# A change to a kernel

A Trainium2 kernel in Tile. Each change is traced through the code before it is run; then its result is given, and at the end why.

## The inputs

From the reference program:

~~~python
kernel_name = 'mk_gnn_resnorm_d1_gnn_128_8f17db'
def setup_inputs(seed: int = 0):
    np.random.seed(seed)
    _w = jnp.asarray
    def _rec_inputs():
        import jax
        import jax.numpy as jnp
        _gk = jax.random.key(seed)
        x = -0.0008691 + 1 * jax.random.normal(jax.random.fold_in(_gk, 1), (50000, 128), jnp.float32)
        _s = jax.random.randint(jax.random.fold_in(_gk, 2), (800000,), 0, 50000, jnp.int32)
        _d = jax.random.randint(jax.random.fold_in(_gk, 3), (800000,), 0, 50000, jnp.int32)
        _loop = jnp.arange(50000, dtype=jnp.int32)
        src = jnp.concatenate([_s, _d, _loop])
        dst = jnp.concatenate([_d, _s, _loop])
        _o = jnp.argsort(dst, stable=True)
        src = src[_o]
        dst = dst[_o]
        edge_type_2 = jax.random.randint(jax.random.fold_in(_gk, 12), (1650000,), 0, 2, jnp.int32)
        return x, src, dst, edge_type_2
    x, src, dst, edge_type_2 = _rec_inputs()
    def _L0_gnn_setup():
        import jax, jax.numpy as jnp
        import numpy as np
        IN_DIM = 128
        OUT_DIM = 128
        N_NODES = 10000
        N_EDGES = 640000
        key = jax.random.key(seed)
        ks = jax.random.split(key, 9)
        X = jax.random.normal(ks[0], (N_NODES, IN_DIM), dtype=jnp.float32)
        edge_index = jax.random.randint(ks[1], (2, N_EDGES), 0, N_NODES, dtype=jnp.int64)
        edge_types = jax.random.randint(ks[2], (N_EDGES,), 0, 2, dtype=jnp.int64)
        s = 1.0 / np.sqrt(IN_DIM)
        W_data = jax.random.uniform(ks[3], (OUT_DIM, IN_DIM), minval=-s, maxval=s, dtype=jnp.float32)
        b_data = jax.random.uniform(ks[4], (OUT_DIM,), minval=-s, maxval=s, dtype=jnp.float32)
        W_control = jax.random.uniform(ks[5], (OUT_DIM, IN_DIM), minval=-s, maxval=s, dtype=jnp.float32)
        b_control = jax.random.uniform(ks[6], (OUT_DIM,), minval=-s, maxval=s, dtype=jnp.float32)
        W_self = jax.random.uniform(ks[7], (OUT_DIM, IN_DIM), minval=-s, maxval=s, dtype=jnp.float32)
        b_self = jax.random.uniform(ks[8], (OUT_DIM,), minval=-s, maxval=s, dtype=jnp.float32)
        return {'X': X, 'edge_index': edge_index, 'edge_types': edge_types, 'W_data': W_data, 'b_data': b_data, 'W_control': W_control, 'b_control': b_control, 'W_self': W_self, 'b_self': b_self}
    _L0_gnn_all = _L0_gnn_setup()
    _L0_gnn_in = {k: v for k, v in _L0_gnn_all.items() if k in ('W_data', 'b_data', 'W_control', 'b_control', 'W_self', 'b_self', )}
    del _L0_gnn_all
    return {
        "x": x,
        "src": src,
        "dst": dst,
        "edge_type_2": edge_type_2,
        "L0_gnn_W_data": _L0_gnn_in["W_data"],
        "L0_gnn_b_data": _L0_gnn_in["b_data"],
        "L0_gnn_W_control": _L0_gnn_in["W_control"],
        "L0_gnn_b_control": _L0_gnn_in["b_control"],
        "L0_gnn_W_self": _L0_gnn_in["W_self"],
        "L0_gnn_b_self": _L0_gnn_in["b_self"],
    }
~~~

## The kernel

This version passes the check below. Parts that the changes do not touch are left out, as marked.

~~~python
import numpy as np
from contextlib import ExitStack
from itertools import zip_longest
import concourse.bacc as bacc
import concourse.bass as bass
import concourse.tile as tile
from concourse import mybir
from concourse._compat import with_exitstack
from concourse.bass_utils import run_bass_kernel_spmd
from concourse.masks import make_identity
F32 = mybir.dt.float32
BF16 = mybir.dt.bfloat16
# ... lines 13 to 23 left out
E = 1650000
P = 128
# ... lines 26 to 28 left out
R = 12
W = 60
Q = 2
PASS = 6
B = 112
C = R * Q
F = 46
LATE = 10
FX = LATE + F
TURNS = (12, 12)
S = sum(TURNS)
# ... lines 40 to 42 left out
R1 = R + 1
C1 = Q * R1
SIZES = [P] * R
SIZE = sum(SIZES)
CE = Q * SIZE
BE = CE + Q * (F + S)
NBLK = 2 + (E + LATE - CE) // BE
REST = E + LATE - CE - (NBLK - 2) * BE
REST_ROWS = [min(n, max(0, REST - q * SIZE - sum(SIZES[:r]))) for q in range(Q) for r, n in enumerate(SIZES)]
RCH = sum(n > 0 for n in REST_ROWS)
assert len(SIZES) == R and sum(REST_ROWS) == REST
GB = 10
GROUPS = -(-NBLK // GB)
GC = GB * C1
AHEAD = 2
SLOTS = 10
RAHEAD = 5
LOOP = 2048.0
# ... lines 61 to 63 left out
NCH = CPP * P
# ... lines 65 to 72 left out
TBL = GROUPS * GB
GS = GB * Q
PAD = 16
SPAN = 8
WIDE = SPAN * B
WG = -(-NBLK // SPAN)
CLAMPED = "it was clamped to this"
def plain(b):
    return b == 0 or b >= NBLK - 1
def row_bcast(ap, n=P):
    return bass.AP(tensor=ap.tensor, offset=ap.offset, ap=[[0, n], *ap.ap])
def straight(ctx, tc, c, x, x_t, edges_t, edges_f, src_x, dst_first, first_p, out):
    nc = tc.nc
# ... lines 86 to 97 stand in the diff
    idx0 = keep.tile([P, C1], I32, name="idx0")
    nc.sync.dma_start(idx0, edges_t[:, :C1])
# ... lines 100 to 110 stand in the diff
    nc.gpsimd.affine_select(out=below, in_=ones_b, pattern=[[1, P]], compare_op=ALU.is_gt, fill=0.0,
                            base=0, channel_multiplier=-1)
    nc.vector.tensor_copy(num_ps, num)
    rank_no = keep.tile([P, FX], F32, name="rank_no")
    nc.vector.tensor_scalar(rank_no, num[:, :FX], -LOOP - LATE, None, op0=ALU.add)
    nc.vector.tensor_copy(rank_no_ps, rank_no)
    node_no = keep.tile([Q * FX, 2 * P], F32, name="node_no")
    nc.gpsimd.iota(node_no, pattern=[[1, 2 * P]], base=1, channel_multiplier=0,
                   allow_small_or_imprecise_dtypes=True)
    to_row = keep.tile([P, 2, P], BF16, name="to_row")
    nc.vector.memset(to_row, 0.0)
# ... lines 122 to 124 left out
    for i, b in enumerate((c["b_data"], c["b_ctrl"], c["b_self"])):
        nc.scalar.dma_start(bias[i:i + 1, :], row_bcast(b, 1))
    ones_f = keep.tile([P, 1], F32, name="ones_f")
    nc.vector.memset(ones_f, 1.0)
    runs = keep.tile([P, 4, PAD + GS + 1], F32, name="runs")
    nc.vector.memset(runs, 0.0)
    fills_f = keep.tile([P, 1], F32, name="fills_f")
    nc.vector.memset(fills_f, float(F))
    last_f = keep.tile([P, 1], F32, name="last_f")
    nc.vector.memset(last_f, float(COLS - 1))
    row_of = keep.tile([GB, 2, GB], BF16, name="row_of")
# ... lines 136 to 141 stand in the diff
    most = keep.tile([P, GROUPS], F32, name="most")
    one_g = {}
    def load_edges(g):
        t = eds.tile([1, GB * X], I32, name="one_g")
        nc.sync.dma_start(t, src_x[None, g * GB * X:(g + 1) * GB * X])
        one_g[g] = t
        t = eds.tile([P, 3, GB, C1], I32, name="sdt", bufs=1)
        nc.sync.dma_start(t.rearrange("p m b c -> p (m b c)"), edges_t[:, g * 3 * GC:(g + 1) * 3 * GC])
        f = eds.tile([GB, 3, Q * FX], I32, name="sdt_f", bufs=1)
        nc.sync.dma_start(f.rearrange("b m f -> b (m f)"), edges_f[g * GB:(g + 1) * GB, :])
        loads[g] = {n: t[:, m] for m, n in enumerate("sdt")} | {n + "f": f[:, m] for m, n in enumerate("sdt")}
# ... lines 153 to 159 left out
    nc.vector.memset(base[:, NBLK - 1:, :], float(N - B))
    before = keep.tile([P, BL, 1], F32, name="before")
    nc.vector.tensor_scalar(before, base, -1.0, None, op0=ALU.add)
    begin = keep.tile([P, BL, Q], F32, name="begin")
    nc.vector.tensor_tensor(begin, first_i, base.to_broadcast([P, BL, Q]), op=ALU.subtract)
    nc.vector.tensor_scalar(begin, begin, 0.0, float(B - W), op0=ALU.max, op1=ALU.min)
    two_p = keep.tile([GB, 2, Q * GROUPS], I32, name="two_p")
    nc.sync.dma_start(two_p, first_p.rearrange("b (m g) -> b m g", m=2))
    base_p = keep.tile([GB, Q * GROUPS], F32, name="base_p")
    nc.vector.tensor_scalar(base_p, two_p[:, 1, :], 0.0, float(N - B), op0=ALU.max, op1=ALU.min)
    begin_p = keep.tile([GB, Q * GROUPS], F32, name="begin_p")
    nc.vector.tensor_tensor(begin_p, two_p[:, 0, :], base_p, op=ALU.subtract)
    nc.vector.tensor_scalar(begin_p, begin_p, 0.0, float(B - W), op0=ALU.max, op1=ALU.min)
    nc.vector.tensor_tensor(begin_p, begin_p, base_p, op=ALU.add)
    nc.vector.tensor_tensor(begin, begin, base.to_broadcast([P, BL, Q]), op=ALU.add)
# ... lines 175 to 180 left out
    shift = keep.tile([1, NBLK], F32, name="shift")
    def block_numbers():
        nc.vector.memset(bases_f, float(N - B))
        nc.vector.tensor_copy(bases_f[:, :NBLK], base[0:1, :NBLK, 0])
        nc.vector.tensor_scalar(wide, first_of_span[:, :, 0:1].to_broadcast([1, WG, SPAN]), float(N - WIDE), None, op0=ALU.min)
        nc.vector.tensor_tensor(within, first_of_span, wide, op=ALU.subtract)
        nc.vector.tensor_tensor(at_i[:, :NBLK, :Q], begin[0:1, :NBLK, :], base[0:1, :NBLK].to_broadcast([1, NBLK, Q]),
                                op=ALU.subtract)
        nc.vector.tensor_scalar(at_i[:, :, 3], within.rearrange("o w s -> o (w s)"), 0.0, float(WIDE - B), op0=ALU.max, op1=ALU.min)
        nc.vector.tensor_scalar(base_i[:, :, 0], wide[:, :, 0], 4.0, None, op0=ALU.mult)
        nc.vector.tensor_scalar(base_i[:, :, 1:1 + SPAN], first_of_span, float(ROW), None, op0=ALU.mult)
        nc.vector.memset(shift, 0.0)
        nc.vector.tensor_tensor(shift[:, 1:], base[0:1, 1:NBLK, 0], base[0:1, :NBLK - 1, 0], op=ALU.subtract)
        nc.vector.tensor_scalar(at_i[:, :NBLK, 2], shift, 0.0, float(B), op0=ALU.max, op1=ALU.min)
# ... lines 195 to 201 left out
    def columns_of(d, t, first, name):
        nz = eds.tile(list(d.shape), F32, name="nz" + name, bufs=1)
        one = ones_f[:d.shape[0], :, None] if len(d.shape) == 3 else ones_f[:d.shape[0], :]
        nc.vector.scalar_tensor_tensor(nz, t, 0.0, one.to_broadcast(list(d.shape)), op0=ALU.not_equal, op1=ALU.mult)
        rel = eds.tile(list(d.shape), F32, name="rel" + name, bufs=1)
        for r, a, f in first(rel, d):
            nc.vector.tensor_tensor(r, a, f, op=ALU.subtract)
        col = eds.tile(list(d.shape), F32, name="col" + name, bufs=1 if name else 2)
        nc.vector.scalar_tensor_tensor(col, nz, float(W), rel, op0=ALU.mult, op1=ALU.add)
        return col, rel, nz
    def check(d, rel, at, name):
        chk = eds.tile(list(d.shape), F32, name="chk" + name, bufs=1)
        nc.vector.scalar_tensor_tensor(chk, d, float(DST_PAD), rel, op0=ALU.is_lt, op1=ALU.mult)
        axes = AX.XY if len(d.shape) == 3 else AX.X
        nc.vector.tensor_reduce(at[0], chk, axes, ALU.min)
        nc.vector.tensor_reduce(at[1], chk, axes, ALU.max)
    def packed(src, col):
        lim = eds.tile(list(col.shape), F32, name="lim", bufs=1)
        nc.vector.scalar_tensor_tensor(lim, col, 0.0, last_f[:, :, None].to_broadcast(list(col.shape)),
                                       op0=ALU.max, op1=ALU.min)
# ... lines 222 to 227 stand in the diff
        steps = "p b (q r) -> p b q r"
        def first_of(rel, d):
            yield (rel.rearrange(steps, r=R1), d.rearrange(steps, r=R1),
                   first[:, :, :, None].to_broadcast([P, GB, Q, R1]))
        def first_of_f(rel, d):
# ... lines 233 to 248 stand in the diff
        check(a["df"], rel_f, [stats[:GB, 1, m, g:g + 1] for m in range(2)], "_f")
        v = packed(a["s"], col)
        v_f = eds.tile([GB, 3, Q * FX], BF16, name="v_f")
        hi = eds.tile([GB, Q * FX], I32, name="hi", bufs=1)
        nc.vector.tensor_single_scalar(hi, a["sf"], COLS.bit_length() - 1, op=ALU.logical_shift_right)
        with nc.allow_low_precision(reason="whole numbers below 256 times a power of two"):
            nc.vector.scalar_tensor_tensor(v_f[:, 0, :], col_f, 0.0, last_f[:GB].to_broadcast([GB, Q * FX]),
                                           op0=ALU.max, op1=ALU.min)
            nc.vector.scalar_tensor_tensor(v_f[:, 1, :], hi, -float(COLS), a["sf"], op0=ALU.mult, op1=ALU.add)
            nc.vector.scalar_tensor_tensor(v_f[:, 2, :], v_f[:, 1, :], -1.0, a["sf"], op0=ALU.mult, op1=ALU.add)
        cb = eds.tile([P, GB, C1], F32, name="cb")
# ... lines 260 to 267 stand in the diff
        nc.vector.scalar_tensor_tensor(up[:, 0, PAD + 1:], rank[:, :, R], -1.0, fills_f.to_broadcast([P, GS]),
                                       op0=ALU.mult, op1=ALU.add)
        if g == 0:
            nc.vector.memset(up[:, 0, PAD:PAD + 1 + at], 0.0)
        else:
            nc.vector.tensor_tensor(up[:, 0, PAD:PAD + 1], late_g[g - 1][:, GS:], late_g[g - 1][:, GS:], op=ALU.max)
        by, i = 1, 0
        while by <= GS:
            nc.vector.tensor_tensor(up[:, 1 - i, PAD:], up[:, i, PAD:], up[:, i, PAD - by:PAD + GS + 1 - by], op=ALU.add)
            by, i = 2 * by, 1 - i
        total = up[:, i, PAD:]
        least, by, i = up[:, i, :], 1, 0
        while by <= GS:
            nc.vector.tensor_tensor(low[:, i, PAD:], least[:, PAD:], least[:, PAD - by:PAD + GS + 1 - by], op=ALU.min)
            least, by, i = low[:, i, :], 2 * by, 1 - i
        late = eds.tile([P, GS + 1], F32, name="late")
# ... lines 284 to 287 left out
        else:
            nc.vector.memset(most[:, g:g + 1], 0.0)
        of_step = rk.rearrange("p b (q r) -> p (b q) r", r=R1)
        nc.vector.tensor_tensor(of_step, of_step, late[:, :GS, None].to_broadcast([P, GS, R1]), op=ALU.subtract)
        stay = eds.tile([P, GB, C1], F32, name="stay")
        nc.vector.scalar_tensor_tensor(stay, rk, F - LOOP, v, op0=ALU.is_ge, op1=ALU.mult)
        col_g[g], rk_g[g], stay_g[g], cb_g[g], vp_g[g] = col, rk, stay, cb, v_f
        if g == GROUPS - 1:
            idxs[NBLK - 1] = a["s"][:, NBLK - 1 - g * GB, :]
    def spread(b):
# ... lines 298 to 312 stand in the diff
                                rank_no_ps[:, None, :].to_broadcast([P, C1, FX]), op=ALU.is_equal)
        new = fil.tile([P, C1, FX], F32, name="new", bufs=1)
        nc.vector.tensor_tensor(new.rearrange("p (q r) f -> p q r f", r=R1), m.rearrange("p (q r) f -> p q r f", r=R1),
                                vf.rearrange("p (q f) -> p q f", f=FX)[:, :, None, :].to_broadcast([P, Q, R1, FX]),
                                op=ALU.mult)
        v = fil.tile([P, C1], F32, name="v_new")
        nc.vector.tensor_reduce(v, new, AX.X, ALU.add)
        vi = fil.tile([P, C1], I32, name="vi")
        nc.vector.tensor_tensor(vi, v, stay_g[g][:, i, :], op=ALU.add)
        idx = fil.tile([P, C1], I32, name="idx", bufs=RAHEAD + 2)
        nc.vector.tensor_single_scalar(idx, vi, COLS.bit_length() - 1, op=ALU.logical_shift_right)
        nc.vector.scalar_tensor_tensor(col_g[g][:, i, :], idx, -float(COLS), vi, op0=ALU.mult, op1=ALU.add)
        idxs[b] = idx
        old = fil.tile([P, C1, FX], F32, name="old", bufs=1)
        nc.vector.tensor_tensor(old, m, cb[:, :, None].to_broadcast([P, C1, FX]), op=ALU.mult)
        by = fil.tile([P, Q, FX], BF16, name="by")
        with nc.allow_low_precision(reason="whole numbers below 256, one of them not 0"):
            nc.vector.tensor_reduce(by, old.rearrange("p (q r) f -> p q f r", r=R1), AX.X, ALU.add)
        bys[b] = by
    def left_out_columns(b):
        if not plain(b):
            pc = sums_at[b % 2]
            nc.tensor.matmul(pc, bys.pop(b).rearrange("p q f -> p (q f)"), ones_b[:, 0:1], start=True, stop=True)
            pcs[b] = pc
    def left_out_matrix(b):
        if not plain(b):
            z = fil.tile([Q * FX, 2, P], BF16, name="z", bufs=RAHEAD + 1)
            at = fil.tile([Q * FX, 1], F32, name="at")
            nc.vector.tensor_copy(at, pcs.pop(b))
            nc.vector.tensor_scalar(z.rearrange("p t n -> p (t n)"), node_no, at, None, op0=ALU.is_equal)
            zs[b] = z
    def left_out_numbers(b):
        if not plain(b):
            z = zs.pop(b)
            pl = ps_l.tile([P, 3, P], F32, name="pl")
            nc.tensor.matmul(pl[:, :2, :].rearrange("p t n -> p (t n)"), ones_b[:Q * FX, :],
                             z.rearrange("p t n -> p (t n)"), start=True, stop=True)
            for t in range(2):
                nc.tensor.matmul(pl[:, 2, :], to_row[:Q * FX, t, :], z[:, t, :], start=t == 0, stop=t == 1)
            pls[b] = pl
    def left_out_rows(b):
        if not plain(b):
            rows = pls[b][:, :2, :B]
            nc.vector.tensor_tensor(rows, rows, xTs[b][:, None, :].to_broadcast([P, 2, B]), op=ALU.mult)
    def chunks_of(b, q):
        n = RCH if b == NBLK - 1 else C if b < NBLK else 0
        return range(q * R, max(q * R, min((q + 1) * R, n)))
    def column(k):
        return k // R * R1 + k % R
    def steps_of(b):
        return [q for q in range(Q) if len(chunks_of(b, q))]
    def passes_of(b):
        of = 2 if b == NBLK - 1 else PASS
        for p in range(C // of):
            q = p * of // R
            yield q, [k for k in chunks_of(b, q) if k // of == p]
# ... lines 369 to 372 left out
    out_bytes = out.rearrange("n d -> (n d)").bitcast(U8)
    wides, places = {}, {}
    def window(b):
        if b % SPAN:
            return
        n = min(SPAN, NBLK - b)
        w = b // SPAN
        _, regs = nc.values_load_multi_w_load_instructions(
            base_i[0:1, w, :1 + n], engines=[SP], min_val=0, max_val=(N - B) * ROW,
            skip_runtime_bounds_check_because=CLAMPED)
        for i in range(n):
            bases[b + i] = regs[1 + i]
        at = nc.s_assert_within(regs[0], 0, (N - WIDE) * 4, skip_runtime_bounds_check_because=CLAMPED)
        xw = stp.tile([P, WIDE], F32, name="xw")
        nc.sync.dma_start(xw.bitcast(U8), x_t_bytes[:, bass.ds(at, 4 * WIDE)])
        wides[w] = xw
    def positions(b):
        _, regs = nc.values_load_multi_w_load_instructions(
            at_i[0:1, b, :], engines=[DVE], min_val=0, max_val=WIDE - B, skip_runtime_bounds_check_because=CLAMPED)
        tops = [B - W] * Q + [B, WIDE - B]
        places[b] = [nc.s_assert_within(r, 0, top, skip_runtime_bounds_check_because=CLAMPED)
                     for r, top in zip(regs, tops)]
        xT = stp.tile([P, B], F32, name="xT", bufs=5)
        nc.vector.tensor_copy(xT, wides[b // SPAN][:, bass.ds(places[b][3], B)])
        xTs[b] = xT
    def onehot(b):
        g, i = divmod(b, GB)
        oh = ohp.tile([P, C1, 2 * W], F32, name="oh")
        nc.vector.tensor_tensor(oh, col_g[g][:, i, :, None].to_broadcast([P, C1, 2 * W]),
                                num_ps[:, None, :].to_broadcast([P, C1, 2 * W]), op=ALU.is_equal)
        ohs[b] = oh
    def counts(b):
        cnt = ohp.tile([P, Q, 2 * W], BF16, name="cnt")
        with nc.allow_low_precision(reason="whole numbers up to R1"):
            nc.vector.tensor_reduce(cnt, ohs[b].rearrange("p (q r) w -> p q w r", r=R1), AX.X, ALU.add)
        cnts[b] = cnt
    ROW_SLOTS = AHEAD + 2
# ... lines 410 to 412 left out
    def offsets(b):
        if not plain(b):
            g, i = divmod(b, GB)
            ats[b] = stp.tile([1, X], I32, name="at_x", bufs=AHEAD + 2)
            nc.vector.tensor_scalar(ats[b], one_g[g][:, i * X:(i + 1) * X], float(ROW), None, op0=ALU.mult)
    def part_of(n, part):
        return -(-n * part // (4 * LOADS)) * 4 if part < LOADS else n
    def single_rows(b, part):
        if part == 0:
            ys[b] = stp.tile([S, Q, D], F32, name="yx", bufs=ROW_SLOTS)
# ... lines 423 to 430 left out
        for pair in zip_longest(*both):
            for dma, sem, q, k, at, row in filter(None, pair):
                copy = dma.dma_start(ys[b][at + k:at + k + 1, q, :].bitcast(U8), x_bytes[:, bass.ds(row, ROW)])
                copy.then_inc(sem, 16)
                tc.no_tile_sem_insts.add(copy.ins.name)
# ... lines 436 to 445 left out
    def gathers(b, ks):
# ... lines 447 to 449 left out
        for k in ks:
            r = REST_ROWS[k] if b == NBLK - 1 else SIZES[k % R]
# ... lines 452 to 455 left out
            tc.no_tile_sem_insts.add(copy.ins.name)
            tc.add_to_no_dep_group(f"rows{b}_{ks[0]}", copy.ins)
        seen[i] += 16 * len(ks)
        wait = nc.tensor.wait_ge(landed[i], seen[i])
        tc.declare_fence(wait.ins, group=f"rows{b}_{ks[0]}")
        return y
    def products(b, q, ks):
        y = gathers(b, ks)
        of_step = chunks_of(b, q)
        if ks[0] == of_step[0]:
            accs[b, q] = ps.tile([P, 3, W], F32, name="acc")
        acc = accs[b, q]
        for k in ks:
            r = REST_ROWS[k] if b == NBLK - 1 else SIZES[k % R]
            nc.tensor.matmul(acc[:, :2, :].rearrange("p t w -> p (t w)"), y[:r, k % PASS, :], ohs[b][:r, column(k), :],
                             start=k == of_step[0], stop=plain(b) and k == of_step[-1])
        if ks[-1] == of_step[-1]:
            if not plain(b):
                if q == 0:
                    rows_fetched(b)
                nc.tensor.matmul(acc[:, :2, :].rearrange("p t w -> p (t w)"), ys[b][:, q, :],
                                 ohs[b][:S, q * R1 + R, :], start=False, stop=True)
            for t in range(2):
                nc.tensor.matmul(acc[:, 2, :], to_row[:, t, :], cnts[b][:, q, t * W:(t + 1) * W],
                                 start=t == 0, stop=t == 1)
    def add(b, q):
        part = sums[b % RING][:, :, bass.ds(places[b][q], W)]
        nc.vector.tensor_tensor(part, accs.pop((b, q)), part, op=ALU.add)
    def begin_sums(b):
        part = sums[b % RING][:, :, :B]
        if b == 0:
            return
        old = sums[(b - 1) % RING][:, :, bass.ds(places[b][2], B)]
        if plain(b):
            nc.vector.tensor_copy(part, old)
        else:
            nc.vector.tensor_tensor(part, pls.pop(b)[:, :, :B], old, op=ALU.add)
    def own_part(b):
        both = ps_o.tile([B, 2, D], F32, name="po")
        po, xT = both[:, 0, :], xTs.pop(b)
        nc.tensor.transpose(both[:, 1, :], xT, c["ident"])
        nc.tensor.matmul(po, xT, c["wselfT"], start=True, stop=False)
        pos[b] = both
    def layer(b):
        if b not in pos:
            own_part(b)
        a = sums[b % RING]
        po = pos[b][:, 0, :]
        nc.tensor.matmul(po, a[0:3, 2, :B], bias, start=False, stop=False)
        for t in range(2):
            nc.tensor.matmul(po, a[:, t, :B], c["wmsgT"][:, t * D:(t + 1) * D], start=False, stop=t == 1)
    def moments(b):
        h = stp.tile([B, D], F32, name="h", bufs=4)
        po = pos.pop(b)
        nc.vector.tensor_copy(h, po[:, 1, :])
        nc.vector.scalar_tensor_tensor(h, po[:, 0, :], 0.0, h, op0=ALU.max, op1=ALU.add)
        st = stp.tile([B, 6], F32, name="st")
        nc.vector.bn_stats(st, h)
        bs = together(b)
        if b == bs[0]:
            mvs[b] = stp.tile([B, 2, 2], F32, name="mv")
        mv = mvs[bs[0]][:, b - bs[0], :]
        nc.vector.bn_aggr(mv, st)
        hs[b] = h
    def together(b):
        return range(b, b + 1) if b == NBLK - 1 else range(b // 2 * 2, min(b // 2 * 2 + 2, NBLK - 1))
    def pair(b):
        return together(b) if b == together(b)[-1] else ()
    def root(bs):
        sd = stp.tile([B, 2], F32, name="sd")
        nc.scalar.activation(sd[:, :len(bs)], mvs[bs[0]][:, :len(bs), 1], AF.Sqrt, bias=c["eps"][:B, :])
        sds[bs[0]] = sd
    def store(bs):
        mv = mvs.pop(bs[0])
        rstd = stp.tile([B, 2], F32, name="rstd")
        nc.vector.reciprocal(rstd[:, :len(bs)], sds.pop(bs[0])[:, :len(bs)])
        for i, b in enumerate(bs):
            o = stp.tile([B, D], F32, name="o", bufs=4)
            nc.vector.tensor_scalar(o, hs.pop(b), mv[:, i, 0:1], rstd[:, i:i + 1], op0=ALU.subtract, op1=ALU.mult)
            os_[b] = o
    def store_rows(b):
        rows = out_bytes[bass.ds(bases.pop(b), B * ROW)].rearrange("(p e) -> p e", e=ROW)
        nc.sync.dma_start(rows, os_.pop(b).bitcast(U8))
    def find_bad():
# ... lines 540 to 549 left out
        nc.vector.tensor_scalar(bad[:, 1:2], mm[:, 1:2], float(W), None, op0=ALU.is_ge)
        gap = keep.tile([1, 5], F32, name="gap")
        nc.vector.tensor_reduce(gap[:, 3:4], within.rearrange("o w s -> o (w s)")[:, :NBLK], AX.X, ALU.min)
        nc.vector.tensor_reduce(gap[:, 4:5], within.rearrange("o w s -> o (w s)")[:, :NBLK], AX.X, ALU.max)
        nc.vector.tensor_scalar(gap[:, 3:4], gap[:, 3:4], 0.0, None, op0=ALU.is_lt)
        nc.vector.tensor_scalar(gap[:, 4:5], gap[:, 4:5], float(WIDE - B), None, op0=ALU.is_gt)
        nc.vector.tensor_reduce(gap[:, 0:1], shift, AX.X, ALU.min)
        nc.vector.tensor_reduce(gap[:, 1:2], shift, AX.X, ALU.max)
        nc.vector.tensor_scalar(gap[:, 0:1], gap[:, 0:1], 0.0, None, op0=ALU.is_lt)
        nc.vector.tensor_scalar(gap[:, 1:2], gap[:, 1:2], float(B), None, op0=ALU.is_gt)
        pb = ps_o.tile([B, 2, D], F32, name="po")[:, 0, :]
        nc.tensor.matmul(pb[:3, 0:1], bad, ones, start=True, stop=True)
        both = keep.tile([3, 1], F32, name="both")
        nc.vector.tensor_copy(both, pb[:3, 0:1])
        pc = ps_o.tile([B, 2, D], F32, name="po")[:, 0, :]
        nc.tensor.matmul(pc[:1, 0:1], both, ones[:3, 0:1], start=True, stop=True)
        nc.vector.tensor_copy(gap[:, 2:3], pc[:1, 0:1])
# ... lines 567 to 572 stand in the diff
    block_numbers()
    for b in range(1, AHEAD + 1):
        offsets(b)
# ... lines 576 to 584 stand in the diff
    for b in range(1, AHEAD):
        onehot(b)
# ... lines 587 to 603 stand in the diff
        if i == 0 and g + 1 < GROUPS:
# ... lines 605 to 669 stand in the diff
    store(pair(b))
    store_rows(b)
def general(ctx, tc, c, x, src, dst, etype, out):
    nc = tc.nc
    ident, eps, wmsgT, wselfT = c["ident"], c["eps"], c["wmsgT"], c["wselfT"]
    const = ctx.enter_context(tc.tile_pool(name="gen", bufs=1))
    dram = ctx.enter_context(tc.tile_pool(name="dram", bufs=1, space=bass.MemoryType.DRAM))
    table = dram.tile([N, 2 * D], F32, name="table")
    cext = dram.tile([2, NCH], F32, name="cext")
    bounds = dram.tile([2, QB * P], I32, name="bounds")
# ... lines 680 to 693 left out
    with tc.tile_pool(name="tab", bufs=2) as tab, \
            tc.tile_pool(name="rng", bufs=2) as rng, \
            tc.tile_pool(name="rng1", bufs=1) as rng1, \
            tc.tile_pool(name="tab_ps", bufs=2, space=bass.MemoryType.PSUM) as tab_ps:
# ... lines 698 to 711 left out
        nc.vector.tensor_scalar(hi, lo, float(NB), None, op0=ALU.add)
        PIECES = 8
        W = NCH // PIECES
        part_f = rng1.tile([P, QB, PIECES], F32, name="part_f")
        part_l = rng1.tile([P, QB, PIECES], F32, name="part_l")
        for i in range(PIECES):
            ext = rng.tile([P, 2, W], F32, name="ext")
            for m in range(2):
                nc.scalar.dma_start(ext[:, m, :], row_bcast(cext[m, i * W:(i + 1) * W]))
            num_f = rng.tile([P, W], F32, name="num_f")
            nc.gpsimd.iota(num_f, pattern=[[1, W]], base=i * W - int(BIG), channel_multiplier=0,
                           allow_small_or_imprecise_dtypes=True)
            num_l = rng.tile([P, W], F32, name="num_l")
            nc.gpsimd.iota(num_l, pattern=[[1, W]], base=i * W + 1, channel_multiplier=0,
                           allow_small_or_imprecise_dtypes=True)
            for q in range(QB):
                s_f = rng.tile([P, W], F32, name="s_f")
                nc.vector.scalar_tensor_tensor(s_f, ext[:, 1, :], lo[:, q:q + 1], num_f,
                                               op0=ALU.is_ge, op1=ALU.mult)
                nc.vector.tensor_reduce(part_f[:, q, i:i + 1], s_f, AX.X, ALU.min)
                s_l = rng.tile([P, W], F32, name="s_l")
                nc.vector.scalar_tensor_tensor(s_l, ext[:, 0, :], hi[:, q:q + 1], num_l,
                                               op0=ALU.is_lt, op1=ALU.mult)
# ... lines 735 to 739 left out
        nc.vector.tensor_scalar(fl_i[:, 0, :], fl[:, 0, :], BIG, None, op0=ALU.add)
# ... lines 741 to 751 left out
        def messages(x_sb, y_sb, np_, js):
            for j0 in range(0, js, 2):
# ... lines 754 to 759 left out
                py = tab_ps.tile([P, 2, 2 * D], F32, name="py")
                for j in range(n):
                    nc.tensor.matmul(py[:np_, j, :], xT[:, j, :np_], wmsgT, start=True, stop=True)
                    nc.vector.tensor_tensor(y_sb[:np_, j0 + j, :], py[:np_, j, :],
                                            bmsg[:np_].rearrange("p t d -> p (t d)"), op=ALU.add)
# ... lines 765 to 776 left out
    grp = ctx.enter_context(tc.tile_pool(name="grp", bufs=2))
    idxp = ctx.enter_context(tc.tile_pool(name="idxp", bufs=G))
    ohp = ctx.enter_context(tc.tile_pool(name="ohp", bufs=2))
    gat = ctx.enter_context(tc.tile_pool(name="gat", bufs=2 * U))
    ps = ctx.enter_context(tc.tile_pool(name="ps", bufs=2, space=bass.MemoryType.PSUM))
    ps_t = ctx.enter_context(tc.tile_pool(name="ps_t", bufs=2, space=bass.MemoryType.PSUM))
    CHUNK_OK = "the search for it gives no other number"
    def unit(first, lo_col, acc_ps, started):
# ... lines 785 to 792 left out
        nc.vector.scalar_tensor_tensor(idx, s, 2.0, ctl, op0=ALU.mult, op1=ALU.add)
        rel = idxp.tile([P, U], F32, name="rel")
        nc.vector.tensor_scalar(rel, d, lo_col, None, op0=ALU.subtract)
        oh = ohp.tile([P, U, NB], F32, name="oh")
        nc.vector.tensor_tensor(oh, rel[:, :, None].to_broadcast([P, U, NB]),
                                node[:, None, :].to_broadcast([P, U, NB]), op=ALU.is_equal)
# ... lines 799 to 804 left out
    with tc.For_i(0, BGROUPS, 1) as g:
# ... lines 806 to 810 left out
        for j in range(G):
# ... lines 812 to 820 left out
            nc.vector.tensor_tensor(acc[:, j, :], pa, bself[:NB, :], op=ALU.add)
        most = nc.values_load(most_t[0:1, bass.ds(g, 1)], min_val=-NCH, max_val=NCH,
                              skip_runtime_bounds_check_because=CHUNK_OK)
        with tc.If(most > U):
            with tc.For_i(0, G, 1) as j:
# ... lines 826 to 832 left out
                with tc.For_i(f + U, e, U) as c:
# ... lines 834 to 836 left out
                    nc.vector.tensor_tensor(acc[:, bass.ds(j, 1), :], acc[:, bass.ds(j, 1), :],
                                            pr[:, None, :], op=ALU.add)
        h = grp.tile([NB, G, D], F32, name="h")
        nc.vector.scalar_tensor_tensor(h, acc, 0.0, x_g, op0=ALU.max, op1=ALU.add)
# ... lines 841 to 850 left out
        for j in range(G):
            nc.vector.tensor_scalar(o[:, j, :], h[:, j, :], mv[:, j, 0:1], rstd[:, j:j + 1],
                                    op0=ALU.subtract, op1=ALU.mult)
        nc.sync.dma_start(out[bass.ds(g * (G * NB), G * NB), :].rearrange("(j p) d -> p j d", p=NB), o)
@with_exitstack
def gnn_resnorm(
    ctx: ExitStack,
# ... lines 858 to 875 left out
):
    nc = tc.nc
    const = ctx.enter_context(tc.tile_pool(name="const", bufs=1))
# ... lines 879 to 885 left out
    with tc.tile_pool(name="wts_ps", bufs=3, space=bass.MemoryType.PSUM) as wts_ps:
# ... lines 887 to 904 left out
def kernel(**inputs):
    arrays = {k: np.ascontiguousarray(inputs[k], dtype=np.float32) for k in _FLOATS}
    lists, fillers = [], []
    for k, pad in (("src", 0), ("dst", DST_PAD), ("edge_type_2", 0)):
        a = np.asarray(inputs[k], dtype=np.int32)
        arrays[k] = np.pad(a, (0, EPAD - E), constant_values=pad)
        end = CE + (NBLK - 2) * BE - LATE
# ... lines 912 to 914 left out
        steps = rest.reshape(TBL - 1, Q, SIZE + S + F)
        cols = np.full((TBL, Q, R1, P), pad, np.int32)
        for r, n in enumerate(SIZES):
            at = sum(SIZES[:r])
            cols[0, :, r, :n] = a[:CE].reshape(Q, SIZE)[:, at:at + n]
            cols[1:, :, r, :n] = steps[:, :, at:at + n]
            cols[NBLK - 1, :, r, :n] = rest[NBLK - 2, :CE].reshape(Q, SIZE)[:, at:at + n]
        cols[1:NBLK - 1, :, R, :S] = steps[:NBLK - 2, :, SIZE:SIZE + S]
        fills = np.full((TBL * Q, FX), pad, np.int32)
        own = steps[:NBLK - 2, :, SIZE + S:].reshape((NBLK - 2) * Q, F)
        fills[Q:(NBLK - 1) * Q, LATE:] = own
        fills[Q + 1:(NBLK - 1) * Q, :LATE] = own[:-1, F - LATE:]
        ones = np.full((TBL, X), pad, np.int32)
        single = steps[:, :, SIZE:SIZE + S]
# ... lines 929 to 931 left out
        firsts.reshape(-1)[Q + 1:(NBLK - 1) * Q] = fills[Q + 1:(NBLK - 1) * Q, 0]
        lists.append(cols.reshape(TBL * C1, P).T.reshape(P, GROUPS, GC))
        fillers.append(fills.reshape(TBL, Q * FX))
        if k == "src":
            arrays["src_x"] = ones.reshape(-1)
        if k == "dst":
            arrays["dst_first"] = firsts.reshape(-1)
            both = np.stack([firsts, np.repeat(firsts[:, :1], Q, 1)]).reshape(2, GROUPS, GB, Q)
            arrays["first_p"] = np.ascontiguousarray(both.transpose(2, 0, 3, 1).reshape(GB, 2 * Q * GROUPS))
    arrays["edges_t"] = np.ascontiguousarray(np.stack(lists, axis=2).reshape(P, GROUPS * 3 * GC))
# ... lines 942 to 954 left out
~~~

## The check

Each version is built for the chip and then run in the instruction-level simulator with its race detector on. The run must end, and the outputs must be finite and agree with the reference within bounds. A version can fail by a data race, a semaphore race, a deadlock, NaN or inf, wrong values, a read of memory that it has not written, or a refusal by the build. The simulator fills memory that was never written with NaN and refuses most reads of bytes that still belong to an earlier tile. Tile gives a tile its slot at its first write; tiles of one tag take their slots in the order in which the code first writes them, while other ready work may be reordered; a deadlock over slots is found when the kernel is built. The race detector takes semaphore waits and drains, with what follows from them, as order. Queue order serves between TensorE's matmuls and transposes, except in the row-tile case below; on another engine it does not order a compute instruction's write after an earlier compute instruction's read, whatever the distance. It also counts as data races, when nothing orders them, two engines on one PSUM bank and 32-partition quadrant, reads included; two matmuls from different row tiles of one tiling mode into one bank and quadrant; and two Pool instructions in which different Q7 cores both read or both write the same 16 partitions, the cores being counted from each operand's start partition. A wait on an engine's compute instruction covers its earlier compute instructions. Most reads of SBUF or PSUM bytes last written under another tensor's name are refused, padding included.

## Change 1, to the kernel above

~~~diff
--- before.py
+++ after.py
@@ -86,12 +86,11 @@
     keep = ctx.enter_context(tc.tile_pool(name="keep", bufs=1))
     keep_ps = ctx.enter_context(tc.tile_pool(name="keep_ps", bufs=1, space=bass.MemoryType.PSUM))
     eds = ctx.enter_context(tc.tile_pool(name="eds", bufs=2))
-    ohp = ctx.enter_context(tc.tile_pool(name="ohp", bufs=AHEAD + 1))
+    ohp = ctx.enter_context(tc.tile_pool(name="ohp", bufs=AHEAD + 2))
     gat = ctx.enter_context(tc.tile_pool(name="gat", bufs=SLOTS))
     fil = ctx.enter_context(tc.tile_pool(name="fil", bufs=2))
     stp = ctx.enter_context(tc.tile_pool(name="stp", bufs=3))
     ps = ctx.enter_context(tc.tile_pool(name="ps", bufs=4, space=bass.MemoryType.PSUM))
-    ps_r = ctx.enter_context(tc.tile_pool(name="ps_r", bufs=1, space=bass.MemoryType.PSUM))
     ps_l = ctx.enter_context(tc.tile_pool(name="ps_l", bufs=1, space=bass.MemoryType.PSUM))
     ps_o = ctx.enter_context(tc.tile_pool(name="ps_o", bufs=1, space=bass.MemoryType.PSUM))
     ctx.enter_context(tc.manual_schedule())
@@ -100,11 +99,12 @@
     num = keep.tile([P, 2 * W], F32, name="num")
     nc.gpsimd.iota(num, pattern=[[1, 2 * W]], base=0, channel_multiplier=0,
                    allow_small_or_imprecise_dtypes=True)
-    FILL = Q * FX + C1
-    small = keep_ps.tile([P, 2 * W + FX + 2 * FILL + 2], F32, name="small")
-    num_ps, rank_no_ps = small[:, :2 * W], small[:, 2 * W:2 * W + FX]
-    lists = [small[:, 2 * W + FX + i * FILL:][:, :FILL] for i in range(2)]
-    sums_at = [small[:Q * FX, 2 * W + FX + 2 * FILL + i:][:, :1] for i in range(2)]
+    fixed = keep_ps.tile([P, 2 * W + FX + 2 * C1], F32, name="fixed")
+    num_ps, rank_no_ps = fixed[:, :2 * W], fixed[:, 2 * W:2 * W + FX]
+    olds = [fixed[:, 2 * W + FX + i * C1:][:, :C1] for i in range(2)]
+    made_ps = keep_ps.tile([P, Q * FX + GS * (R + 1) + 2], F32, name="made")
+    vf_ps, rank = made_ps[:, :Q * FX], made_ps[:, Q * FX:Q * FX + GS * (R + 1)].rearrange("p (s r) -> p s r", r=R + 1)
+    sums_at = [made_ps[:Q * FX, Q * FX + GS * (R + 1) + i:][:, :1] for i in range(2)]
     ones_b = keep.tile([P, P], BF16, name="ones_b")
     nc.vector.memset(ones_b, 1.0)
     below = keep.tile([P, P], BF16, name="below")
@@ -136,6 +136,7 @@
     nc.vector.tensor_copy(row_of[:, 0, :], c["ident"][:GB, :GB])
     nc.vector.tensor_scalar(row_of[:, 1, :], c["ident"][:GB, :GB], float(COLS), None, op0=ALU.mult)
     loads = {}
+    hs_g = {}
     col_g, rk_g, stay_g, cb_g, vp_g, late_g = {}, {}, {}, {}, {}, {}
     stats = keep.tile([P, 2, 2, GROUPS], F32, name="stats")
     nc.vector.memset(stats, 0.0)
@@ -222,6 +223,20 @@
         v = eds.tile(list(col.shape), F32, name="v")
         nc.vector.scalar_tensor_tensor(v, src, float(COLS), lim, op0=ALU.mult, op1=ALU.add)
         return v
+    def loops(g):
+        a = loads[g]
+        steps = "p b (q r) -> p b q r"
+        h = eds.tile([P, GB, Q, R1], BF16, name="h_loop", bufs=1)
+        nc.vector.memset(h, 0.0)
+        nc.vector.tensor_tensor(h[:, :, :, :R], a["s"].rearrange(steps, r=R1)[:, :, :, :R],
+                                a["d"].rearrange(steps, r=R1)[:, :, :, :R], op=ALU.is_equal)
+        hs_g[g] = h.rearrange("p b q r -> p (b q) r")
+    def ranks(g):
+        hs_ = hs_g[g]
+        nc.tensor.matmul(rank, below, hs_, start=True, stop=False)
+        for r in range(R):
+            nc.tensor.matmul(rank[:, :, r + 1:], ones_b, hs_[:, :, r:r + 1].to_broadcast([P, GB * Q, R - r]),
+                             start=False, stop=r == R - 1)
     def columns(g):
         a = loads.pop(g)
         first = begin[:, g * GB:(g + 1) * GB, :]
@@ -233,16 +248,7 @@
             each = "b (q f) -> b q f"
             yield (rel.rearrange(each, f=FX), d.rearrange(each, f=FX),
                    begin_p.rearrange("b (q g) -> b q g", q=Q)[:, :, g:g + 1].to_broadcast([GB, Q, FX]))
-        h = eds.tile([P, GB, Q, R1], BF16, name="h_loop", bufs=1)
-        nc.vector.memset(h, 0.0)
-        nc.vector.tensor_tensor(h[:, :, :, :R], a["s"].rearrange(steps, r=R1)[:, :, :, :R],
-                                a["d"].rearrange(steps, r=R1)[:, :, :, :R], op=ALU.is_equal)
-        rank = ps_r.tile([P, GB * Q, R1], F32, name="rank")
-        hs_ = h.rearrange("p b q r -> p (b q) r")
-        nc.tensor.matmul(rank, below, hs_, start=True, stop=False)
-        for r in range(R):
-            nc.tensor.matmul(rank[:, :, r + 1:], ones_b, hs_[:, :, r:r + 1].to_broadcast([P, GB * Q, R - r]),
-                             start=False, stop=r == R - 1)
+        hs_ = hs_g.pop(g)
         col, rel, nz = columns_of(a["d"], a["t"], first_of, "")
         check(a["d"], rel, [stats[:, 0, m, g:g + 1] for m in range(2)], "")
         col_f, rel_f, _ = columns_of(a["df"], a["tf"], first_of_f, "_f")
@@ -260,8 +266,8 @@
         nc.vector.scalar_tensor_tensor(cb, nz, float(P), a["d"], op0=ALU.mult, op1=ALU.add)
         nc.vector.tensor_tensor(cb, cb, before[:, g * GB:(g + 1) * GB, :].to_broadcast([P, GB, C1]), op=ALU.subtract)
         rk = eds.tile([P, GB, C1], F32, name="rk")
-        nc.vector.scalar_tensor_tensor(rk.rearrange("p b c -> p (b c)"), h.rearrange("p b q r -> p (b q r)"), -LOOP,
-                                       rank.rearrange("p s r -> p (s r)"), op0=ALU.mult, op1=ALU.add)
+        nc.vector.scalar_tensor_tensor(rk.rearrange("p b (q r) -> p (b q) r", r=R1), hs_, -LOOP, rank,
+                                       op0=ALU.mult, op1=ALU.add)
         at = Q if g == 0 else 0
         n = (min((g + 1) * GB, NBLK - 1) - g * GB) * Q
         up, low = runs[:, :2], runs[:, 2:]
@@ -298,15 +304,13 @@
         if plain(b):
             return
         g, i = divmod(b, GB)
-        vf = lists[b % 2][:, :Q * FX]
         for m in range(3):
-            nc.tensor.matmul(vf, row_of[:, min(m, 1), i:i + 1].to_broadcast([GB, P]), vp_g[g][:, m, :], start=m == 0, stop=m == 2)
+            nc.tensor.matmul(vf_ps, row_of[:, min(m, 1), i:i + 1].to_broadcast([GB, P]), vp_g[g][:, m, :], start=m == 0, stop=m == 2)
     def fill(b):
         if plain(b):
             return
         g, i = divmod(b, GB)
-        two = lists[b % 2]
-        vf, cb = two[:, :Q * FX], two[:, Q * FX:]
+        vf, cb = vf_ps, olds[b % 2]
         nc.vector.tensor_copy(cb, cb_g[g][:, i, :])
         m = fil.tile([P, C1, FX], F32, name="m", bufs=1)
         nc.vector.tensor_tensor(m, rk_g[g][:, i, :, None].to_broadcast([P, C1, FX]),
@@ -567,6 +571,8 @@
         total = keep.tile([1, 1], F32, name="total")
         nc.vector.tensor_reduce(total, gap, AX.X, ALU.add)
         nc.vector.tensor_copy(c["bad"], total)
+    loops(0)
+    ranks(0)
     columns(0)
     spread(1)
     fill(1)
@@ -576,9 +582,6 @@
     window(0)
     onehot(0)
     counts(0)
-    left_out_columns(1)
-    left_out_matrix(1)
-    positions(0)
     clear_sums()
     spread(2)
     fill(2)
@@ -587,17 +590,11 @@
         counts(b)
         for part in range(LOADS):
             single_rows(b, part)
-    made, fresh = 2, [2]
-    ready = []
-    for b in range(NBLK):
+    made, fresh = 2, [1, 2]
+    late_pcs, ready = [], []
+    for b in range(NBLK - 1):
         if b == NBLK - 2:
             find_bad()
-        if b == NBLK - 1:
-            if pair(b - 2):
-                store(pair(b - 2))
-                ready.extend(pair(b - 2))
-            while ready:
-                store_rows(ready.pop(0))
         if b + 3 < NBLK:
             window(b + 3)
         g, i = divmod(b, GB)
@@ -605,65 +602,82 @@
             load_edges(g + 1)
         due, fresh = fresh, range(made + 1, min(b + RAHEAD, made + (2 if b > GB // 2 else 1), NBLK - 1) + 1)
         made += len(fresh)
-        for f in fresh:
-            spread(f)
-        if b > 0:
-            add(b - 1, steps_of(b - 1)[-1])
-        begin_sums(b)
-        if b == NBLK - 1:
-            layer(b - 1)
-            moments(b - 1)
-            root(pair(b - 1))
-            own_part(b)
-            store(pair(b - 1))
-            for done in pair(b - 1):
-                store_rows(done)
-            for step, ks in passes_of(b):
-                if ks:
-                    products(b, step, ks)
-                    if step not in steps_of(b)[-1:] and ks[-1] == chunks_of(b, step)[-1]:
-                        add(b, step)
-            break
         offsets(b + AHEAD + 1)
         if b + AHEAD < NBLK:
             onehot(b + AHEAD)
             counts(b + AHEAD)
-        last = steps_of(b)[-1:]
+        if i == GB // 2 - 2 and g + 1 < GROUPS:
+            loops(g + 1)
+        for f in fresh:
+            spread(f)
+            fill(f)
         for q, (step, ks) in enumerate(passes_of(b)):
             if ks:
                 products(b, step, ks)
-            if q == 0:
+            if q == 1 and b > 0:
+                if b > 1:
+                    layer(b - 2)
+                left_out_numbers(b - 1)
+            if q == 2:
+                for f in late_pcs:
+                    left_out_matrix(f)
                 for f in due:
                     left_out_columns(f)
-                for f in fresh:
-                    fill(f)
-            if q == 1 and b > 0:
-                layer(b - 1)
-            if q == 1:
-                left_out_numbers(b + 1)
-            if ks and step not in last and ks[-1] == chunks_of(b, step)[-1]:
-                add(b, step)
-            if q == 1 and b > 0:
-                moments(b - 1)
-            if q == 1:
-                for f in due:
-                    left_out_matrix(f)
-            if q == 1 and b + 1 < NBLK:
-                positions(b + 1)
-                left_out_rows(b + 1)
-            if q == 2 and i == GB // 2 - 1 and g + 1 < GROUPS:
-                columns(g + 1)
-            if q == 1 and b > 1 and pair(b - 2):
-                store(pair(b - 2))
-                ready.extend(pair(b - 2))
+                late_pcs = due
+                if i == GB // 2 - 2 and g + 1 < GROUPS:
+                    ranks(g + 1)
+            if q == 2 and b > 0:
+                positions(b - 1)
+                left_out_rows(b - 1)
+                begin_sums(b - 1)
+                for step in steps_of(b - 1):
+                    add(b - 1, step)
+                if b > 1:
+                    moments(b - 2)
+                if b > 2 and pair(b - 3):
+                    store(pair(b - 3))
+                    ready.extend(pair(b - 3))
+                if b > 1 and pair(b - 2):
+                    root(pair(b - 2))
+                if i == GB // 2 - 1 and g + 1 < GROUPS:
+                    columns(g + 1)
             if q < LOADS and not plain(b + AHEAD):
                 single_rows(b + AHEAD, q)
-            if q == 3 and b > 0 and pair(b - 1):
-                root(pair(b - 1))
             if q == 3 and ready:
                 store_rows(ready.pop(0))
     b = NBLK - 1
-    add(b, steps_of(b)[-1])
+    layer(b - 2)
+    left_out_numbers(b - 1)
+    positions(b - 1)
+    left_out_rows(b - 1)
+    begin_sums(b - 1)
+    for step in steps_of(b - 1):
+        add(b - 1, step)
+    moments(b - 2)
+    if pair(b - 3):
+        store(pair(b - 3))
+        ready.extend(pair(b - 3))
+    if pair(b - 2):
+        root(pair(b - 2))
+    layer(b - 1)
+    if pair(b - 2):
+        store(pair(b - 2))
+        ready.extend(pair(b - 2))
+    while ready:
+        store_rows(ready.pop(0))
+    positions(b)
+    begin_sums(b)
+    moments(b - 1)
+    root(pair(b - 1))
+    own_part(b)
+    store(pair(b - 1))
+    for done in pair(b - 1):
+        store_rows(done)
+    for step, ks in passes_of(b):
+        if ks:
+            products(b, step, ks)
+            if ks[-1] == chunks_of(b, step)[-1]:
+                add(b, step)
     layer(b)
     moments(b)
     root(pair(b))
~~~

### Trace

1. Hunks in order.
- Pools: `ohp` goes from 3 to 4 slots; `ps_r` (one PSUM bank) goes.
- PSUM: `small` becomes `fixed` (numbers, rank numbers, two `olds`) and `made` (`vf_ps`, `rank`, `sums_at`). `vf_ps` is now single.
- `hs_g` added; `loops(g)` and `ranks(g)` are split out of `columns(g)`.
- `rk` reads `hs_` and the fixed `rank`.
- `spread`/`fill` use `vf_ps` and `olds[b % 2]`.
- Prologue: `loops(0)`, `ranks(0)` added; `left_out_columns(1)`, `left_out_matrix(1)`, `positions(0)` removed; `fresh = [1, 2]`.
- Main loop: ends at NBLK-2. `spread(f)` and `fill(f)` come before the products; `left_out_matrix(late_pcs)`, then `left_out_columns(due)`, come at q == 2. Layers, sums, moments and stores run a block or more later.
- Epilogue: the last blocks are written out.

2. Constants. R1 = 13, C1 = 26, FX = 56, GS = 20, SIZE = 1536, CE = 3072, BE = 3072 + 2·70 = 3212. NBLK = 2 + 1646938 // 3212 = 514. C / PASS = 4 passes, q = 0..3; passes 0 and 1 are step 0, passes 2 and 3 are step 1.

3. PSUM space. `fixed` is 120 + 56 + 52 = 228 fp32 = 912 B. `made` is 112 + 260 + 2 = 374 fp32 = 1496 B. Each fits one 2048 B bank. Banks: 2 + `ps` 4 + `ps_l` 1 + `ps_o` 1 = 8. It fits exactly.

4. Do the three groups in `made` spoil one another's accumulation? The Trainium skill's PSUM page says a `first_mm` clears the bits of the whole bank and leaves the data. `ranks` issues its 13 matmuls without another group between; `spread` issues its three together; `sums_at` takes a single matmul. No group is reopened after another start. `rank` data survives later spreads until `columns`. This closes.

5. Operands of the new ops. `rk` has `hs_` in SBUF and `rank` in PSUM; `m` has `rk_g` in SBUF and `rank_no_ps`; `new` has `m` and `vf_ps`; `old` has `m` and `cb` in `olds`. Each has at most one PSUM input, written as fp32. The `h` memset covers column R, so `ranks` reads no unwritten bytes. Legal.

6. Group order. `load_edges(g+1)` is at i = 0, `loops(g+1)` and `ranks(g+1)` at i = 3, `columns(g+1)` at i = 4. `columns` pops `hs_g` and `loads` after both were used. The first `fill` of group 1 is f = 10, at b = 6, after `columns(1)` at b = 4. This closes.

7. Accumulators. `acc(b,0)` at pass 0 takes the slot of `acc(b-2,0)`, added at q == 2 of b-1; `acc(b,1)` at pass 2 takes that of `acc(b-2,1)`, likewise added in b-1. Four slots are enough. `po(b-2)` at q == 1 needs `moments(b-3)`, issued at q == 2 of b-1. `pl(b-1)` needs `begin_sums(b-2)`, also in b-1. All close.

8. Fresh list by hand. Before b = 0: made = 2, fresh = [1, 2].
- b = 0: due [1, 2], fresh [3], late [].
- b = 1: due [3], fresh [4], late [1, 2].
- b = 5: due [7], fresh [8], late [6].
- b = 6 (`b > GB // 2`): `min(11, 10, 513)` = 10, so due [8], fresh [9, 10], late [7].
- b = 7: due [9, 10], fresh [11, 12], late [8].
`onehot(b + AHEAD)` finds its `fill` already issued: `onehot(3)` at b = 1 follows `fill(3)` at b = 0.

9. Slots of `by`. `by = fil.tile([P, Q, FX], BF16, name="by")` has no bufs of its own, so it has the two of `fil`. Its only reader is `nc.tensor.matmul(pc, bys.pop(b)...)` in `left_out_columns`. Formerly that ran on `due` before `fill` of `fresh`; now `fill(f)` precedes it. Can a third `by` be needed with two unread?
- b = 0: by(1), by(2) are live; `fill(3)` needs the slot of by(1), whose reader comes at q == 2 of the same iteration. With no late matrix, TensorE can get there past `spread(3)` and passes 0 to 2, none of which needs the end of `fill(3)`. If each engine advances in its own order, this is only a stall.
- b = 1: `fill(4)` takes the slot of by(2), read in b = 0. Free. The same holds through b = 5.

10. b = 6. `fill(9)` takes the slot of by(7), read in b = 5. `fill(10)` needs the slot of by(8). The reader, `left_out_columns(8)`, comes at q == 2, after `left_out_matrix(7)`. That matrix reads `sums_at[1]` with `nc.vector.tensor_copy(at, pcs.pop(b))`; `left_out_columns(8)` writes `sums_at[0]`, different bytes of the same bank of `made`. Serialization of two engines within a PSUM tensor's bank makes the matmul wait for the copy. The copy stands behind `fill(10)` on VectorE. That is already a ring, resting on the bank rule.

11. Does a ring exist by bytes alone? At b = 7, `fill(12)` needs the slot of by(10), freed by `left_out_columns(10)`. That matmul writes `sums_at[0]`. The same word holds the result of `left_out_columns(8)` until `left_out_matrix(8)` copies it. `late_pcs` is [8], so this copy is in the q == 2 body of b = 7, behind `fill(12)` in VectorE's code order. So: by(12) write → matmul of 10 → copy of 8 → after by(12) write. This closes on itself regardless of bank granularity.

12. Could reordering break it? The copy for block 7 or 8 is otherwise ready, and a free scheduler could pull it ahead. The kernel enters `tc.manual_schedule()`, whose name and use indicate that code order is kept; its body is not printed, so this is the main uncertainty. If one global order is kept instead, the b = 0 case in step 9 already blocks, again over a slot.

13. Other places. `idx` has 7 slots for blocks b..b+5. `z` has 6 slots; `left_out_matrix(f)` precedes `left_out_numbers(f)`: f = 1 is made at b = 1 and used at b = 2. `xT` has 5 slots, `h` 4, `o` 4; blocks b-4 to b-2 are live for `h`. The fourth `oh` adds 26·120·4 = 12480 B and `cnt` 480 B; the whole SBUF total cannot be formed from the printed lines.

14. `begin_sums(b-1)` precedes both `add(b-1, step)` and follows `left_out_rows(b-1)`, so the sums stay complete. `layer(b-2)` reads sums finished an iteration before. The epilogue forms blocks 512 and 513 in the same order. No wrong value follows from the printed lines.

15. Weighing. The deciding access is the `by` write in a `fill` now placed before its predecessor's reader. The ring is at b = 6 by bank and b = 7 by bytes, and a stricter order meets the slot shortage at b = 0. The forecast is a deadlock over a slot, found at the build. What remains is the chance that the scheduler moves the ready copies ahead, and a small one of SBUF space.

Verdict before the run: it deadlocks (chance of passing: 13 in 100).

### Result

The version deadlocked.

~~~text
DeadlockException: Deadlock detected!
Tile y_3715 (needed by I-3718, InstDMACopy from kernel.py::456) is waiting for a slot of tag 'y' (without tag= or offset=, a tile's tag is its name) of pool 'gat' (bufs=10); all of that tag's slots are held by y_2806, y_2880, y_3054, y_3095, y_3151, y_3206, y_3380, y_3421, y_3486, y_3541.
Tile by_2529 (needed by I-2530, InstTensorReduce from kernel.py::334) is waiting for a slot of tag 'by' (without tag= or offset=, a tile's tag is its name) of pool 'fil' (bufs=2); all of that tag's slots are held by by_2185, by_2510.
If the tiles on a line above must be live at the same time, raise bufs= for their tag or give some of them another tag.
  line 962, in kernel: with tile.TileContext(nc) as tc:
~~~

## Trying a fix

Step 10 found it: at b = 6, by_2185, by_2510 and by_2529 are by(8), by(9) and by(10), with two slots. The line for y_3715 follows from it. Step 11's b = 7 keeps 9 to 12 unread, so `by` needs four slots.

~~~diff
--- before.py
+++ after.py
@@ -330,5 +330,5 @@
         old = fil.tile([P, C1, FX], F32, name="old", bufs=1)
         nc.vector.tensor_tensor(old, m, cb[:, :, None].to_broadcast([P, C1, FX]), op=ALU.mult)
-        by = fil.tile([P, Q, FX], BF16, name="by")
+        by = fil.tile([P, Q, FX], BF16, name="by", bufs=4)
         with nc.allow_low_precision(reason="whole numbers below 256, one of them not 0"):
             nc.vector.tensor_reduce(by, old.rearrange("p (q r) f -> p q f r", r=R1), AX.X, ALU.add)
~~~

With four slots, fill(10) takes a free one, fill(11) a fourth or a freed one, and fill(12) the slot of by(8), read at b = 6. Later blocks leave at most three unread. The copies of `sums_at` then precede the matmuls that reuse it. Two more slots cost 448 bytes per partition, beside 12960 for `oh` and `cnt`. The SBUF total and a hidden race in the left-out lines remain the risks; passing is more likely than not. Chance of passing: 66 in 100.

The patched version passed the check.

The pass confirms that four slots of `by` close the ring at b = 6 and leave no fault the check finds; three were not tried, and the patched version was not run on a chip. The patch cures the fault for the check, adds no order, and keeps every move of the change. It gives up 448 bytes per partition before padding. Putting `spread(f)` and `fill(f)` together behind `left_out_columns` would be another place, but takes back part of the change.

## Why change 1 failed

The deciding rule is that a tile without a free slot waits for the last use of an earlier tile of its tag; the failing run's message gives it. The wait of that last use for the copy of another block in the same bank comes from Tile's tracking of PSUM banks; it is read from the code, for the message prints only the slots and their holders. That VectorE keeps code order is inferred from `manual_schedule`. Before the change, `left_out_columns(f)` for `due` stood ahead of `fill(f)` for `fresh`, which protected two slots.

On a chip. The build stops while the instructions are being ordered, so no program exists and nothing reaches a chip.

The trace in hindsight. The forecast of a deadlock was right, and steps 10 and 11 decided it. The recounts of steps 2, 3 and 8 hold: 514 blocks, 912 B and 1496 B, fresh [9, 10] at b = 6.

Step 12 rested on a guess about `manual_schedule`. The failing run bears out that the ready copies were not pulled ahead. Its other branch, a block already at b = 0, does not fit two fills only 19 ids apart, since `single_rows(1)` with its many copies stands between `fill(2)` and `fill(3)`.

Step 11's ring at b = 7 was not reached, and the four slots of the patched version remove it too. Step 13 left the SBUF total open; the passing build settles that the fourth `oh` and the two more `by` fit.

To carry over. When a producer is moved ahead of the consumer of earlier tiles of its tag, count the unread tiles at each write of the producer, above all where an iteration produces more than one and in the iteration after it. Where they exceed the slots, check whether the consumer waits, for instance through a shared PSUM bank or word, on an instruction coded behind the producer on the producer's engine; without such a wait the shortage may be only a stall.
